# A change to a kernel

A Trainium2 kernel in raw Bass. Each change is traced through the code before it is run; then its result is given, and at the end why.

## The inputs

From the reference program:

~~~python
kernel_name = 'mk_decoder_postln_d2_seqx_r8_a5d8b7'
~~~

The reference program's inputs, by name, type and shape:

~~~text
x: float32 [8, 128, 512]
ctx_4096: float32 [8, 128, 512]
L0_attn_w1: float32 [512, 512]
L0_attn_w2: float32 [512, 512]
L0_attn_b2: float32 [512]
L0_attn_sparse_mask: float32 [512, 512]
L0_ffn_base_W: float32 [512, 512]
L0_ffn_router_W: float32 [8, 512]
L0_ffn_lora_A: float32 [8, 512, 16]
L0_ffn_lora_B: float32 [8, 16, 512]
L1_attn_in_proj_w: float32 [18560, 512]
L1_attn_conv_w: float32 [10240, 1, 4]
L1_attn_conv_b: float32 [10240]
L1_attn_dt_bias: float32 [128]
L1_attn_A_log: float32 [128]
L1_attn_D: float32 [128]
L1_attn_norm_w: float32 [8192]
L1_attn_out_proj_w: float32 [512, 8192]
L1_xattn_Wq: float32 [512, 4096]
L1_xattn_Wk: float32 [512, 1024]
L1_xattn_Wv: float32 [512, 1024]
L1_xattn_Wo: float32 [4096, 512]
L1_xattn_q_norm_w: float32 [128]
L1_xattn_k_norm_w: float32 [128]
L1_ffn_gate: float32 [8, 16]
L1_ffn_kernel: float32 [512, 512]
L1_ffn_bias: float32 [512]
L1_ffn_lora_A: float32 [16, 32, 512]
L1_ffn_lora_B: float32 [16, 512, 32]
L1_ffn_lora_A_shared: float32 [32, 512]
L1_ffn_lora_B_shared: float32 [512, 32]
~~~

## The kernel

This version passes the check below. Parts that the changes do not touch are left out, as marked.

~~~python
from contextlib import ExitStack
import concourse.bass as bass
from concourse import mybir
F32 = mybir.dt.float32
F32R = mybir.dt.float32r
ALU = mybir.AluOpType
ACT = mybir.ActivationFunctionType
AX = mybir.AxisListType
P = 128
NB = 8
S = 128
T = NB * S
D = 512
KD = D // P
# ... lines 15 to 19 left out
HM, PM, NM, GM, KM = 128, 64, 128, 8, 4
# ... lines 21 to 25 left out
WSLOT = 3
# ... lines 27 to 29 left out
HQ, HK, HD = 32, 8, 128
GQ = HQ // HK
KV = 2 * S
# ... lines 33 to 39 stand in the diff
        sb = self.keep
        self.X = sb("X", [P, NB, D])
        self.XH = sb("XH", [P, KD, T], F32R)
        self.XL = sb("XL", [P, KD, T], F32R)
# ... lines 44 to 49 left out
        self.bank = [self.pair[i // 2][:, (i % 2) * 512:(i % 2 + 1) * 512] for i in range(8)]
    def keep(self, name, shape, dt=F32):
        return self.ctx.enter_context(self.nc.sbuf_tensor(name, shape, dt))
    def sem(self, name):
        handle = self.nc.alloc_semaphore(name)
        self.sems.append(handle)
        return handle
# ... lines 57 to 60 left out
    def end_stage(self):
        self.nc.clear_and_free_semaphores(self.sems)
        self.nc.all_engine_barrier()
        self.sems = []
# ... lines 65 to 76 left out
class Attention:
# ... lines 78 to 80 left out
        self.areas = {"decay": slab, "w": slab + 4 * 2 * KD * T, "kv": slab + 4 * (2 * KD * T + 9 * D),
                      "hs": slab + 4 * (2 * KD * T + 13 * D)}
# ... lines 83 to 92 left out
        held, c.sems = c.sems, []
        self.w_in = [c.sem(f"e_w_in{i}") for i in range(4)]
# ... lines 95 to 99 left out
        self.sems, c.sems = c.sems, held
    def place(self, name, shape, dt, area, words=0):
        return self.nc.alloc_sbuf_tensor_at(name, shape, dt, offset=self.areas[area] + 4 * words)
# ... lines 103 to 118 left out
    def w_hi(self, act, m):
# ... lines 120 to 128 left out
    def w_lo(self, pool, m):
        hi, lo = self.halves(m)
# ... lines 131 to 146 left out
class NormSems:
    def __init__(self, c, tag):
        self.summed = c.sem(tag + "_norm_summed")
        self.stats = c.sem(tag + "_norm_stats")
        self.moments = c.sem(tag + "_norm_moments")
        self.vareps = c.sem(tag + "_norm_vareps")
        self.rstd = c.sem(tag + "_norm_rstd")
        self.normed = c.sem(tag + "_norm_normed")
        self.turned = c.sem(tag + "_norm_turned")
        self.hi = c.sem(tag + "_norm_hi")
        self.lo = c.sem(tag + "_norm_lo")
def norm_moments(c, v, s, b):
    v.wait_ge(s.summed, b + 1)
    v.bn_stats(c.stats[:, b, :], c.X[:, b, :]).then_inc(s.stats, 1)
    v.wait_ge(s.stats, b + 1)
    v.bn_aggr(c.moments[:, b, :], c.stats[:, b, :]).then_inc(s.moments, 1)
def norm_rstd(c, pool, s, b):
    pool.wait_ge(s.moments, b + 1)
    pool.tensor_scalar(c.rstd[:, b, :], c.moments[:, b, 1:2], 1e-5, None, ALU.add).then_inc(s.vareps, 1)
    pool.wait_ge(s.vareps, b + 1)
    pool.tensor_tensor(c.rstd[:, b, :], c.rstd[:, b, :], c.mhalf[:, 0:1], ALU.pow).then_inc(s.rstd, 1)
def norm_apply(c, v, s, b):
    v.wait_ge(s.rstd, b + 1)
    v.tensor_scalar(c.X[:, b, :], c.X[:, b, :], c.moments[:, b, 0:1], c.rstd[:, b, :],
                    ALU.subtract, ALU.mult).then_inc(s.normed, 1)
def turn(c, pe, s, b, bank, ring=1):
    pe.wait_ge(s.normed, b + 1)
    if b >= ring:
        pe.wait_ge(s.lo, b - ring + 1)
    for k in range(KD):
        last = pe.transpose(bank[:, k * P:(k + 1) * P], c.X[:, b, k * P:(k + 1) * P], c.ident[:])
    last.then_inc(s.turned, 1)
def turned_hi(c, act, s, b, bank):
    act.wait_ge(s.turned, b + 1)
    act.activation(c.XH[:, :, b * S:(b + 1) * S], bank[:, :].rearrange("p (k t) -> p k t", k=KD),
                   ACT.Copy).then_inc(s.hi, 1)
def turned_lo(c, v, s, b, bank):
    v.wait_ge(s.hi, b + 1)
    v.tensor_tensor(c.XL[:, :, b * S:(b + 1) * S], bank[:, :].rearrange("p (k t) -> p k t", k=KD),
                    c.XH[:, :, b * S:(b + 1) * S].bitcast(F32), ALU.subtract).then_inc(s.lo, 1)
def three_pass(pe, out, wh, wl, xh, xl, first, last):
    pe.matmul(out, wh, xh, start=first, stop=False)
    pe.matmul(out, wh, xl, start=False, stop=False)
    return pe.matmul(out, wl, xh, start=False, stop=last)
def sems(c, prefix, names):
    return {n: c.sem(prefix + n) for n in names.split()}
def stage_masked_dense(c, x, w1, w2t, mask, b2, identity, nxt):
    nc = c.nc
    with ExitStack() as st:
        def sb(name, shape, dt=F32):
            return st.enter_context(nc.sbuf_tensor(name, shape, dt))
# ... lines 198 to 201 left out
        A = sb("a_attn", [P, KD, D])
        AH = sb("a_attn_hi", [P, KD, D], F32R)
        AL = sb("a_attn_lo", [P, KD, D], F32R)
        Y = sb("a_y", [P, 2, D])
        x_in = [c.sem(f"a_x_in{b}") for b in range(NB)]
        w_in = [c.sem(f"a_w_in{k}") for k in range(KD)]
        const_in, mask_in, consts, next_in = (c.sem("a_" + n) for n in ("const_in", "mask_in", "consts", "next_in"))
        product, masked, attn_hi, attn_lo = (c.sem("a_" + n) for n in ("product", "masked", "attn_hi", "attn_lo"))
        dense, biased, gelu = (c.sem("a_" + n) for n in ("dense", "biased", "gelu"))
        first = NormSems(c, "a0")
        s = NormSems(c, "a")
        def x_bank(b):
            return c.bank[4 + b % 4]
        with nc.Block() as block:
            @block.sync
            def _(sp):
                for k in range(KD):
                    sp.dma_start(W1[:, k, :], w1[k * P:(k + 1) * P, :]).then_inc(w_in[k], 16)
                sp.dma_start(c.ident[:], identity).then_inc(const_in, 16)
                for b in range(NB):
                    sp.dma_start(c.X[:, b, :], x[b]).then_inc(x_in[b], 16)
                sp.dma_start(nxt["DFT"][:], nxt["dft"]).then_inc(next_in, 16)
                for b in range(NB):
                    sp.dma_start(nxt["CTX"][:, b, :], nxt["ctx"][b]).then_inc(next_in, 16)
                sp.wait_ge(next_in, 16 * (1 + NB))
            @block.scalar
            def _(act):
# ... lines 229 to 243 left out
            def _(pool):
                pool.memset(c.mhalf[:], -0.5).then_inc(consts, 1)
                pool.wait_ge(consts, 1)
                for k in range(KD):
                    pool.wait_ge(attn_hi, k + 1)
                    pool.tensor_tensor(AL[:, k, :], A[:, k, :], AH[:, k, :].bitcast(F32),
                                       ALU.subtract).then_inc(attn_lo, 1)
                for b in range(NB):
                    pool.wait_ge(gelu, b + 1)
                    pool.tensor_tensor(c.X[:, b, :], c.X[:, b, :], Y[:, b % 2, :], ALU.add).then_inc(s.summed, 1)
                    if b:
                        norm_rstd(c, pool, s, b - 1)
                norm_rstd(c, pool, s, NB - 1)
            @block.vector
            def _(v):
# ... lines 259 to 277 left out
            def _(pe):
# ... lines 279 to 337 left out
def autocorrelation_inputs(c, st, ctx, dft):
    def sb(name, shape, dt=F32):
        return st.enter_context(c.nc.sbuf_tensor(name, shape, dt))
    return dict(CTX=sb("b_ctx", [P, NB, D]), DFT=sb("b_dft", [P, 12 * P]), ctx=ctx, dft=dft)
def stage_autocorrelation(c, loaded, nxt):
    nc = c.nc
    with ExitStack() as st:
        def sb(name, shape, dt=F32):
            return st.enter_context(nc.sbuf_tensor(name, shape, dt))
# ... lines 347 to 350 left out
        R1, R2 = sb("b_less8", [P, D]), sb("b_less9", [P, D])
# ... lines 352 to 355 left out
        W = sb("b_weights", [P, 2, D])
# ... lines 357 to 367 left out
        with nc.Block() as block:
            @block.sync
            def _(sp):
                for t, src in ((nxt["A"], nxt["router_lora_a"].rearrange("(k p) n -> p k n", p=P)),
                               (nxt["W"], nxt["base_t"].rearrange("(k p) n -> p k n", p=P)),
                               (nxt["B"], nxt["lora_b"])):
                    sp.dma_start(t[:], src).then_inc(q["next_in"], 16)
                sp.wait_ge(q["next_in"], 48)
            @block.tensor
            def _(pe):
# ... lines 378 to 437 left out
            def _(act):
# ... lines 439 to 455 left out
                def exp(b):
# ... lines 457 to 494 left out
            def _(pool):
# ... lines 496 to 500 left out
                        pool.tensor_tensor(nxt["AL"][:], nxt["A"][:], nxt["AH"][:].bitcast(F32),
                                           ALU.subtract).then_inc(q["next_lo"], 1)
                    if b in (2, 3, 4, 5):
                        pool.wait_ge(q["next_hi"], b)
                        pool.tensor_tensor(nxt["WL"][:, b - 2, :], nxt["W"][:, b - 2, :],
                                           nxt["WH"][:, b - 2, :].bitcast(F32), ALU.subtract)\
                            .then_inc(q["next_lo"], 1)
            @block.vector
            def _(v):
# ... lines 510 to 586 left out
def routed_weights(c, st, base_t, router_lora_a, lora_b):
    def sb(name, shape, dt=F32):
        return st.enter_context(c.nc.sbuf_tensor(name, shape, dt))
    return dict(W=sb("c_w", [P, KD, D]), WH=sb("c_w_hi", [P, KD, D], F32R), WL=sb("c_w_lo", [P, KD, D], F32R),
                A=sb("c_a", [P, KD, NR]), AH=sb("c_a_hi", [P, KD, NR], F32R), AL=sb("c_a_lo", [P, KD, NR], F32R),
                B=sb("c_b", [P, D]), base_t=base_t, router_lora_a=router_lora_a, lora_b=lora_b)
def stage_routed_lora(c, w):
    nc = c.nc
    WH, WL, AH, AL, B = w["WH"], w["WL"], w["AH"], w["AL"], w["B"]
    with ExitStack() as st:
        def sb(name, shape, dt=F32):
            return st.enter_context(nc.sbuf_tensor(name, shape, dt))
# ... lines 599 to 602 left out
        MID, MT = sb("c_mid", [P, 2, P]), sb("c_mid_t", [P, 2, P])
# ... lines 604 to 607 left out
        def x_bank(b):
            return c.bank[ring[b % 3]]
# ... lines 610 to 612 left out
                def low(b):
                    t = slice(b * S, (b + 1) * S)
                    if b >= 2:
                        pe.wait_ge(q["mid"], b - 1)
                    for k in range(KD):
                        last = three_pass(pe, c.bank[b % 2][:, 0:NR], c.XH[:, k, t], c.XL[:, k, t],
                                          AH[:, k, :], AL[:, k, :], k == 0, k == KD - 1)
                    last.then_inc(q["low_ready"], 1)
# ... lines 621 to 657 left out
            def _(pool):
                pool.memset(L[:], NEG).then_inc(q["const"], 1)
                for b in range(NB):
                    norm_rstd(c, pool, s, b)
# ... lines 662 to 706 left out
def stage_mixer_dt(c, m, w_dt, dt_bias, a_log, params, rows):
    nc = c.nc
    with ExitStack() as st:
        def sb(name, shape, dt=F32):
            return st.enter_context(nc.sbuf_tensor(name, shape, dt))
        W = sb("d0_w", [P, KD, P])
        WH, WL = sb("d0_w_hi", [P, KD, P], F32R), sb("d0_w_lo", [P, KD, P], F32R)
        BIAS, A, NA = sb("d0_bias", [P, 1]), sb("d0_a", [P, 1]), sb("d0_neg_a", [P, 1])
        U, N, EX, LN, Z = (sb("d0_" + n, [P, T]) for n in "u n e l z".split())
        q = sems(c, "d0_", "in_ const w_hi w_lo x_ready u abs exp one log inverse rest ratio dt a neg_a decay "
                           "cut stored turned copied")
        with nc.Block() as block:
            @block.sync
            def _(sp):
                sp.dma_start(W[:], w_dt.rearrange("p (k n) -> p k n", k=KD)).then_inc(q["in_"], 16)
                sp.dma_start(BIAS[:], dt_bias.rearrange("(p o) -> p o", o=1)).then_inc(q["in_"], 16)
                sp.dma_start(A[:], a_log.rearrange("(p o) -> p o", o=1)).then_inc(q["in_"], 16)
                sp.dma_start(m["PAR"][:], params).then_inc(q["in_"], 16)
                sp.wait_ge(q["cut"], 1)
                sp.dma_start(rows, N[:]).then_inc(q["stored"], 16)
                sp.wait_ge(q["stored"], 16)
# ... lines 728 to 761 left out
            def _(pool):
                pool.memset(m["ONE2"][:], 1.0).then_inc(q["const"], 1)
                pool.memset(m["MASK"][:], 1.0).then_inc(q["const"], 1)
                pool.wait_ge(q["const"], 2)
                pool.affine_select(out=m["MASK"][:], in_=m["MASK"][:], compare_op=ALU.is_ge, fill=0.0, base=0,
                                   pattern=[[1, S]], channel_multiplier=-1).then_inc(q["const"], 1)
                pool.tensor_copy(m["DELTA"][:].rearrange("p (n t) -> p n t", t=P), c.ident[:]
                                 .rearrange("p (o t) -> p o t", o=1).broadcast_to([P, 8, P])).then_inc(q["const"], 1)
                pool.wait_ge(q["decay"], 1)
                pool.memset(N[:].rearrange("p (b t) -> p b t", b=NB)[:, :, 0:1], 0.0).then_inc(q["cut"], 1)
            @block.vector
            def _(v):
                v.wait_ge(q["w_hi"], 1)
                v.tensor_tensor(WL[:], W[:], WH[:].bitcast(F32), ALU.subtract).then_inc(q["w_lo"], 1)
# ... lines 776 to 796 left out
def stage_mixer(c, m, w_groups, wo_groups, rows, e):
    nc = c.nc
    with ExitStack() as st:
        def sb(name, shape, dt=F32):
            return st.enter_context(nc.sbuf_tensor(name, shape, dt))
        WR = e.place("d_w", [P, WSLOT, KD, P], F32, "w")
        WH = e.place("d_w_hi", [P, WSLOT, KD, P], F32R, "w", WSLOT * D)
        WL = e.place("d_w_lo", [P, WSLOT, KD, P], F32R, "w", 2 * WSLOT * D)
# ... lines 805 to 815 left out
        PC, PD, PN = sb("d_conv", [P, NCONV, KM + 1]), sb("d_d", [P, JT]), sb("d_nw", [P, JT])
        VAR, RV = sb("d_var", [P, NB]), sb("d_rstd", [P, NB])
        w_in = [c.sem(f"d_w_in{i}") for i in range(WSLOT)]
# ... lines 819 to 852 left out
        def x_bank(b):
            return c.bank[(0, 1, 4, 5)[b % 4]]
# ... lines 855 to 859 left out
        with nc.Block() as block:
            @block.sync
            def _(sp):
# ... lines 863 to 902 left out
            def _(pe):
# ... lines 904 to 1010 left out
            def _(act):
                def w_hi(g, i):
# ... lines 1013 to 1027 left out
                def evac(g, i):
                    n = conv_row(i)
                    for u in units(i):
# ... lines 1031 to 1039 left out
                        act.activation(conv_place(i)[:, t], proj_pair(i)[:, t], ACT.Identity,
                                       bias=PC[:, n, KM:KM + 1], scale=PC[:, n, KM - 1:KM]).then_inc(q["evac"], 1)
                def silu(g, i):
                    for u in units(i):
                        act.wait_ge(q["tap"], START + 3 * (g * NU + u + 1))
                        dst = conv_place(i)[:, unit_tokens(i, u)]
                        act.activation(dst, dst, ACT.Silu).then_inc(q["silu"], 1)
                def gate(g, j):
# ... lines 1048 to 1118 left out
            def _(pool):
                def w_lo(g, i):
# ... lines 1121 to 1190 left out
            def _(v):
# ... lines 1192 to 1203 left out
                def conv(g, i):
                    n = conv_row(i)
                    for u in units(i):
                        item = g * NU + u
                        dst = batches(conv_place(i)[:, unit_tokens(i, u)])
                        src = batches(proj_pair(i)[:, unit_tokens(i, u)])
# ... lines 1210 to 1222 left out
                def decay(g, j, e):
# ... lines 1224 to 1251 left out
                def acc(g, last_group):
# ... lines 1253 to 1312 left out
def layer1_mixer(c, a, e):
    nc = c.nc
    rows = nc.dram_tensor("token_decays", (GM, JT, 2 * T), F32).ap()
    with ExitStack() as st:
        def sb(name, shape):
            return st.enter_context(nc.sbuf_tensor(name, shape, F32))
        m = dict(DTT=sb("m_dt", [P, NB, HM]),
                 DELTA=e.place("m_delta", [P, 2 * HALF], F32, "kv", T), PAR=sb("m_par", [P, GM, NCONV * (KM + 1) + 2 * JT]), MASK=sb("m_mask", [P, S]),
                 ONE2=sb("m_one2", [P, 2]))
        stage_mixer_dt(c, m, a["L1_w_dt"], a["L1_attn_dt_bias"], a["L1_attn_A_log"], a["L1_params"],
                       rows.rearrange("g j (e t) -> (g j e) t", e=2))
# ... lines 1324 to 1330 stand in the diff
    with ExitStack() as st:
        def sb(name, shape, dt=F32):
            return st.enter_context(nc.sbuf_tensor(name, shape, dt))
# ... lines 1334 to 1339 stand in the diff
        WQH, WQL, WOH, WOL = e.WQH, e.WQL, e.WOH, e.WOL
        KH, KL = sb("e_k_hi", [P, 2, KV], F32R), sb("e_k_lo", [P, 2, KV], F32R)
        VH, VL = sb("e_v_hi", [P, 3, 2, HD], F32R), sb("e_v_lo", [P, 3, 2, HD], F32R)
        QN, QSQ, KSQ = sb("e_q", [P, GQ * HD]), e.place("e_q_sq", [P, GQ, HD], F32, "w", 2 * GQ * D), sb("e_k_sq", [P, 2, HD])
        QH, QL = sb("e_q_hi", [P, 2, GQ * S], F32R), sb("e_q_lo", [P, 2, GQ * S], F32R)
        KN = sb("e_k_norm", [P, 2, 2, HD])
        RK, RQ = sb("e_rk", [P, 2, 2]), sb("e_rq", [P, 2, GQ])
        PR = sb("e_probs", [P, 2, GQ, KV])
        PTH, PTL = sb("e_probs_t_hi", [P, 2, GQ * S], F32R), sb("e_probs_t_lo", [P, 2, GQ * S], F32R)
# ... lines 1349 to 1356 stand in the diff
        PT = (c.bank[4], c.bank[5])
        OB, OUT = c.bank[6], c.bank[7]
        def side(ap, kv):
            return ap[:, :].rearrange("p (s c d) -> p s c d", s=2, c=2)[:, :, kv, :]
        def tokens(n):
            return slice((n % NB) * S, (n % NB + 1) * S)
        def ahead(eng, sem, count):
            if count > 0:
                eng.wait_ge(q[sem], count)
        with nc.Block() as block:
            @block.sync
            def _(sp):
# ... lines 1369 to 1374 stand in the diff
                    kh = n // NB
                    if n % NB == 0:
                        pe.wait_ge(q["w_split"], max(e.number(kh, K_ITEM), e.number(kh, V_ITEM)) + 1)
                    if n < NB:
                        pe.wait_ge(ct["lo"], n + 1)
                    ahead(pe, "k_lo", n)
# ... lines 1381 to 1385 left out
                    last.then_inc(q["kv_proj"], 1)
                def project_q(n):
                    kh = n // NB
                    if n % NB == 0:
                        pe.wait_ge(q["w_split"], e.number(kh, GQ - 1) + 1)
# ... lines 1391 to 1395 left out
                    last.then_inc(q["q_proj"], 1)
# ... lines 1397 to 1423 left out
                def attend(n):
                    pe.wait_ge(q["v_lo"], n + 1)
                    ahead(pe, "o_lo", n)
                    for k in range(2):
                        pe.wait_ge(q["pt_lo"], 2 * n + k + 1)
# ... lines 1429 to 1431 left out
                def out(n):
                    kh = n // NB
                    if n % NB == 0:
                        pe.wait_ge(q["w_split"], e.number(kh, O_ITEM + GQ - 1) + 1)
                    pe.wait_ge(q["o_lo"], n + 1)
                    ahead(pe, "acc", n)
                    for h in range(GQ):
                        last = three_pass(pe, OUT[:, :], OH[:, h, :], OL[:, h, :], WOH[kh % 2][:, h, :],
                                          WOL[kh % 2][:, h, :], h == 0, h == GQ - 1)
# ... lines 1441 to 1447 stand in the diff
                turn_q(0)
                project_kv(1)
# ... lines 1450 to 1465 left out
                    turn_k(n + 3)
                    out(n)
# ... lines 1468 to 1485 stand in the diff
                    act.wait_ge(q["kv_proj"], n + 1)
                    ahead(act, "k_norm", n - 1)
# ... lines 1488 to 1492 left out
                    act.activation(VH[:, n % 3, :, :], side(KVB, 1), ACT.Copy).then_inc(q["v_hi"], 1)
                def k_hi(n):
                    act.wait_ge(q["k_turned"], n + 1)
                    ahead(act, "scored", GQ * (n - 1))
                    act.activation(KH[:, n % 2, :], KVB[:, 0:KV], ACT.Copy, scale=NW[:, 1:2]).then_inc(q["k_hi"], 1)
# ... lines 1498 to 1504 left out
                def q_hi(n):
                    act.wait_ge(q["q_turned"], n + 1)
                    ahead(act, "scored", GQ * (n - 1))
                    act.activation(QH[:, n % 2, :], QB[:, :], ACT.Copy, scale=NW[:, 0:1]).then_inc(q["q_hi"], 1)
                def exp(n):
# ... lines 1510 to 1512 left out
                    for h in range(GQ):
                        act.activation(PR[:, n % 2, h, :], score_bank(h), ACT.Exp, bias=NM[:, n % 2, h:h + 1],
                                       scale=RQ[:, n % 2, h:h + 1], accum_out=SUM[:, n % 2, h:h + 1])\
                           .then_inc(q["exp"], 1)
                def probs_hi(n):
                    for k in range(2):
                        act.wait_ge(q["pt_ready"], 2 * n + k + 1)
                        ahead(act, "o_ready", n)
                        act.activation(PTH[:, k, :], PT[k][:, :], ACT.Copy).then_inc(q["pt_hi"], 1)
                def o_hi(n):
                    act.wait_ge(q["o_ready"], n + 1)
                    ahead(act, "out_ready", n)
# ... lines 1525 to 1531 stand in the diff
                q_sq(0)
                q_hi(0)
                e.w_hi(act, 6)
                evac_kv(1)
                e.w_hi(act, 7)
                exp(0)
# ... lines 1538 to 1547 left out
                for n in range(U - 3):
# ... lines 1549 to 1551 left out
                    for m in keys_in(n):
                        e.w_hi(act, m)
                    probs_hi(n + 1)
                    exp(n + 2)
                    k_hi(n + 3)
# ... lines 1557 to 1573 stand in the diff
                    pool.wait_ge(q["k_var"], n + 1)
                    pool.tensor_tensor(RK[:, n % 2, :], RK[:, n % 2, :], c.mhalf[:, 0:2], ALU.pow)\
                        .then_inc(q["k_rk"], 1)
                def q_power(n):
                    pool.wait_ge(q["q_var"], n + 1)
                    pool.tensor_tensor(RQ[:, n % 2, :], RQ[:, n % 2, :], c.mhalf[:, 0:GQ], ALU.pow)\
# ... lines 1580 to 1593 left out
                for n in range(U - 3):
                    k_power(n + 3)
                    for m in keys_in(n) + weights_in(n):
                        e.w_lo(pool, m)
                    q_power(n + 3)
                    if n + 5 < NB:
# ... lines 1600 to 1607 stand in the diff
                    v.wait_ge(q["k_sq"], n + 1)
                    v.tensor_scalar(RK[:, n % 2, :], RK[:, n % 2, :], 1.0 / HD, 1e-6, ALU.mult, ALU.add)\
                     .then_inc(q["k_var"], 1)
                def v_lo(n):
                    v.wait_ge(q["v_hi"], n + 1)
                    v.tensor_tensor(VL[:, n % 3, :, :], side(KVB, 1), VH[:, n % 3, :, :].bitcast(F32),
                                    ALU.subtract).then_inc(q["v_lo"], 1)
                def k_norm(n):
                    v.wait_ge(q["k_rk"], n + 1)
                    ahead(v, "k_turned", n - 1)
                    v.tensor_tensor(KN[:, n % 2, :, :], side(KVB, 0),
                                    RK[:, n % 2, :].rearrange("p (s o) -> p s o", o=1).broadcast_to([P, 2, HD]),
                                    ALU.mult).then_inc(q["k_norm"], 1)
                def k_lo(n):
                    v.wait_ge(q["k_hi"], n + 1)
                    v.scalar_tensor_tensor(KL[:, n % 2, :], KVB[:, 0:KV], NW[:, 1:2], KH[:, n % 2, :].bitcast(F32),
                                           ALU.mult, ALU.subtract).then_inc(q["k_lo"], 1)
                def q_copy(n):
                    v.wait_ge(q["q_proj"], n + 1)
# ... lines 1627 to 1633 left out
                def q_lo(n):
                    v.wait_ge(q["q_hi"], n + 1)
                    v.scalar_tensor_tensor(QL[:, n % 2, :], QB[:, :], NW[:, 0:1], QH[:, n % 2, :].bitcast(F32),
                                           ALU.mult, ALU.subtract).then_inc(q["q_lo"], 1)
# ... lines 1638 to 1649 left out
                def softmax_sum(n):
                    x = n % 2
                    v.wait_ge(q["exp"], GQ * (n + 1))
# ... lines 1653 to 1655 left out
                    v.tensor_tensor(PR[:, x, :, :], PR[:, x, :, :],
                                    RS[:, x, :].rearrange("p (h o) -> p h o", o=1).broadcast_to([P, GQ, KV]),
                                    ALU.mult).then_inc(q["probs"], 1)
                def probs_lo(n):
                    for k in range(2):
                        v.wait_ge(q["pt_hi"], 2 * n + k + 1)
                        v.tensor_tensor(PTL[:, k, :], PT[k][:, :], PTH[:, k, :].bitcast(F32), ALU.subtract)\
                         .then_inc(q["pt_lo"], 1)
                def o_lo(n):
                    v.wait_ge(q["o_hi"], n + 1)
                    v.tensor_tensor(OL[:].rearrange("p h t -> p (h t)"), OB[:, :],
                                    OH[:].rearrange("p h t -> p (h t)").bitcast(F32), ALU.subtract)\
                     .then_inc(q["o_lo"], 1)
                def acc(n):
                    b = n % NB
                    v.wait_ge(q["out_ready"], n + 1)
                    v.tensor_tensor(c.X[:, b, :], c.X[:, b, :], OUT[:, :], ALU.add).then_inc(q["acc"], 1)
                    if n >= TAIL:
                        v.wait_ge(q["acc"], n + 1)
                        v.bn_stats(c.stats[:, b, :], c.X[:, b, :]).then_inc(s.stats, 1)
# ... lines 1676 to 1682 stand in the diff
                q_copy(0)
                k_norm(0)
                k_lo(0)
# ... lines 1686 to 1705 left out
                for n in range(U - 3):
# ... lines 1707 to 1713 left out
                    probs_lo(n + 1)
                    softmax_max(n + 2)
                    q_copy(n + 3)
                    softmax_sum(n + 2)
# ... lines 1718 to 1727 stand in the diff
                turned(1)
# ... lines 1729 to 1872 stand in the diff
        with ExitStack() as st:
            loaded = autocorrelation_inputs(c, st, a["ctx"], a["dft"])
            stage_masked_dense(c, a["x"], a["L0_attn_w1"], a["L0_attn_w2t"], a["L0_attn_sparse_mask"],
                               a["L0_attn_b2"], a["identity"], loaded)
            c.end_stage()
            weights = routed_weights(c, st, a["L0_ffn_base_t"], a["L0_ffn_low"], a["L0_ffn_lora_b"])
            if LAST >= 2:
                stage_autocorrelation(c, loaded, weights)
                c.end_stage()
            if LAST >= 3:
                stage_routed_lora(c, weights)
                c.end_stage()
        if LAST >= 4:
# ... lines 1886 to 1904 stand in the diff
    a["x"], a["ctx"] = g["x"], g["ctx_4096"]
    a["ctx_t"] = g["ctx_4096"].reshape(T, D).T
# ... lines 1907 to 1937 left out
    a["L1_ffn_sel"] = np.tile(np.eye(RL, dtype=np.float32), (P // RL, 1))
# ... lines 1939 to 1954 left out
~~~

## The check

Each version is built for the chip and then run in the instruction-level simulator with its race detector on. The run must end, and the outputs must be finite and agree with the reference within bounds. A version can fail by a data race, a semaphore race, a deadlock, NaN or inf, wrong values, a read of memory that it has not written, or a refusal by the build. The simulator fills memory that was never written with NaN and refuses most reads of bytes that still belong to an earlier tile.

## Change 1, to the kernel above

~~~diff
--- before.py
+++ after.py
@@ -33,7 +33,7 @@
 TK = NB * KV
 NL, RL = 16, 32
 START = 64
-LAST = 6
+LAST = 5
 class Core:
     def __init__(self, nc, ctx):
         self.nc, self.ctx, self.sems = nc, ctx, []
@@ -1324,7 +1324,7 @@
         c.end_stage()
         stage_mixer(c, m, a["L1_w_groups"], a["L1_wo_groups"], rows, e)
         c.end_stage()
-def stage_cross_attention(c, e):
+def stage_cross_attention(c, e, a, result):
     nc, q, ct = c.nc, e.q, e.ct
     U = HK * NB
     TAIL = U - NB
@@ -1334,6 +1334,7 @@
         CH, CL, WKH, WKL = e.CH, e.CL, e.WKH, e.WKL
         e.WQH.append(sb("e_wq_hi1", [P, GQ, KD, P], F32R))
         e.WQL.append(sb("e_wq_lo1", [P, GQ, KD, P], F32R))
+        e.areas["wo"] = nc.sbuf_base
         for x in range(2):
             e.WOH.append(sb(f"e_wo_hi{x}", [P, GQ, D], F32R))
             e.WOL.append(sb(f"e_wo_lo{x}", [P, GQ, D], F32R))
@@ -1349,8 +1350,32 @@
         OH, OL = sb("e_o_hi", [P, GQ, S], F32R), sb("e_o_lo", [P, GQ, S], F32R)
         NW = sb("e_norm_w", [P, 2])
         MX, NM, SUM, RS = (sb("e_" + n, [P, 2, GQ]) for n in "mx nm sum rs".split())
+        NT = NL * RL // P
+        R2 = 2 * RL
+        LA, LB = e.place("f_la", [P, NT, D], F32, "w"), e.place("f_lb", [P, NT, D], F32, "w", GQ * D)
+        MIX = e.place("f_mix", [P, NT, NB, RL], F32, "wo")
+        GATE = e.place("f_gate", [P, NT, NB], F32, "wo", NT * NB * RL)
+        SEL = e.place("f_sel", [P, RL], F32, "wo", NT * NB * (RL + 1))
+        AT = e.place("f_at", [P, KD, RL], F32, "wo", NT * NB * (RL + 1) + RL)
+        BIAS = e.place("f_bias", [P, D], F32, "wo", NT * NB * (RL + 1) + RL + KD * RL)
+        W = e.place("f_w", [P, KD, D], F32, "wo", GQ * D)
+        WH, WL = e.place("f_w_hi", [P, KD, D], F32R, "decay"), e.place("f_w_lo", [P, KD, D], F32R, "decay", KD * D)
+        AH = e.place("f_a_hi", [P, KD, NB, R2], F32R, "decay", 2 * KD * D)
+        AL = e.place("f_a_lo", [P, KD, NB, R2], F32R, "decay", 2 * KD * D + KD * NB * R2)
+        BT = e.place("f_bt", [R2, 2, D], F32, "kv")
+        MID = e.place("f_mid", [R2, 2, S], F32, "kv", 2 * D)
         c.sems = c.sems + e.sems
         s = NormSems(c, "e")
+        fq = sems(c, "f_", "la_in mix_in w_in bt_in mix w_hi w_lo at_hi at_lo am am_hi am_lo bt_ready bt low_ready mid "
+                           "out_ready biased stored")
+        fs = NormSems(c, "f")
+        MIX_DMAS = 1 + NT * (P // RL)
+        def low_bank(b):
+            return c.bank[6 + b % 2][0:R2, 0:S]
+        def am_bank(k):
+            return c.bank[0][:, k * NB * RL:(k + 1) * NB * RL] if k < 2 else c.bank[k][:, 0:NB * RL]
+        def x_bank(b):
+            return c.bank[(b + 1) % 2]
         KVB, QB = c.bank[0], c.bank[1]
         def score_bank(h):
             return c.bank[2 + h // 2][:, (h % 2) * KV:(h % 2 + 1) * KV]
@@ -1369,6 +1394,27 @@
                 sp.dma_start(NW[:], e.norm_w).then_inc(q["const"], 16)
                 for m in range(EARLY, HK * NI):
                     e.w_raw(sp, m)
+                sp.wait_ge(q["q_proj"], TAIL)
+                sp.dma_start(LA[:], a["L1_ffn_la"]).then_inc(fq["la_in"], 16)
+                sp.dma_start(LB[:], a["L1_ffn_lb"]).then_inc(fq["la_in"], 16)
+                sp.wait_ge(q["out_ready"], TAIL)
+                sp.dma_start(SEL[:], a["L1_ffn_sel"]).then_inc(fq["mix_in"], 16)
+                for t in range(NT):
+                    for n in range(P // RL):
+                        row = t * (P // RL) + n
+                        sp.dma_start(GATE[n * RL:(n + 1) * RL, t, :],
+                                     a["L1_ffn_gate_t"][row:row + 1, :].broadcast_to([RL, NB])).then_inc(fq["mix_in"], 16)
+                sp.dma_start(W[:], a["L1_ffn_kernel"].rearrange("(k p) n -> p k n", p=P)).then_inc(fq["w_in"], 16)
+                sp.dma_start(AT[:], a["L1_ffn_as_t"].rearrange("(k p) r -> p k r", p=P)).then_inc(fq["w_in"], 16)
+                sp.dma_start(BIAS[:], a["L1_ffn_bias"].rearrange("(o n) -> o n", o=1).broadcast_to([P, D]))\
+                  .then_inc(fq["w_in"], 16)
+                sp.wait_ge(q["kv_proj"], U)
+                for x in range(2):
+                    sp.dma_start(BT[RL:, x, :], a["L1_ffn_bs_t"]).then_inc(fq["bt_in"], 16)
+                for b in range(NB):
+                    sp.wait_ge(fs.normed, b + 1)
+                    sp.dma_start(result[b], c.X[:, b, :]).then_inc(fq["stored"], 16)
+                sp.wait_ge(fq["stored"], 16 * NB)
             @block.tensor
             def _(pe):
                 def project_kv(n):
@@ -1441,7 +1487,53 @@
                     last.then_inc(q["out_ready"], 1)
                 def turns(*batches):
                     for b in batches:
-                        turn(c, pe, s, b, c.bank[b % 2], 2)
+                        turn(c, pe, s, b, x_bank(b), 2)
+                def adapters_a(k):
+                    if k == 0:
+                        pe.wait_ge(fq["la_in"], 32)
+                        pe.wait_ge(fq["mix"], NT)
+                        pe.wait_ge(q["k_lo"], U)
+                    elif k == 2:
+                        pe.wait_ge(q["exp"], GQ * U)
+                    for n in range(NT):
+                        last = pe.matmul(am_bank(k), LA[:, n, k * P:(k + 1) * P],
+                                         MIX[:, n, :, :].rearrange("p b r -> p (b r)"), start=n == 0, stop=n == NT - 1)
+                    last.then_inc(fq["am"], 1)
+                def adapters_b(h):
+                    if h == 0:
+                        pe.wait_ge(q["pt_lo"], 2 * U)
+                    for n in range(NT):
+                        last = pe.matmul(c.bank[4 + h][:, :], MIX[:, n, 4 * h:4 * h + 4, :].rearrange("p b r -> p (b r)"),
+                                         LB[:, n, :], start=n == 0, stop=n == NT - 1)
+                    last.then_inc(fq["bt_ready"], 1)
+                def low(b):
+                    t = slice(b * S, (b + 1) * S)
+                    if b == 0:
+                        pe.wait_ge(fq["am_lo"], KD)
+                        pe.wait_ge(fq["at_lo"], KD)
+                        pe.wait_ge(q["o_lo"], U)
+                    if b == 1:
+                        pe.wait_ge(q["acc"], U)
+                    if b >= 2:
+                        pe.wait_ge(fq["mid"], b - 1)
+                    pe.wait_ge(s.lo, b + 1)
+                    for k in range(KD):
+                        last = three_pass(pe, low_bank(b), AH[:, k, b, :], AL[:, k, b, :], c.XH[:, k, t], c.XL[:, k, t],
+                                          k == 0, k == KD - 1)
+                    last.then_inc(fq["low_ready"], 1)
+                def base(b):
+                    t = slice(b * S, (b + 1) * S)
+                    bank = c.bank[2 + b % 2]
+                    if b == 0:
+                        pe.wait_ge(fq["w_lo"], KD)
+                    if b >= 2:
+                        pe.wait_ge(fs.summed, b - 1)
+                    for k in range(KD):
+                        three_pass(pe, bank[:, :], c.XH[:, k, t], c.XL[:, k, t], WH[:, k, :], WL[:, k, :], k == 0, False)
+                    pe.wait_ge(fq["mid"], b + 1)
+                    pe.wait_ge(fq["bt"], b + 1)
+                    pe.matmul(bank[:, :], MID[:, b % 2, :], BT[:, b % 2, :], start=False, stop=True)\
+                      .then_inc(fq["out_ready"], 1)
                 project_kv(0)
                 project_q(0)
                 turn_k(0)
@@ -1468,18 +1560,31 @@
                 attend(U - 3)
                 turn_q(U - 1)
                 turn_probs(U - 2)
+                adapters_a(0)
+                adapters_a(1)
                 score(U - 1)
                 pe.wait_ge(q["q_lo"], U)
-                turns(0, 1)
+                turns(0)
+                pe.wait_ge(fq["am_lo"], 2)
+                turns(1)
                 out(U - 3)
                 attend(U - 2)
+                turns(2, 3)
                 turn_probs(U - 1)
-                turns(2, 3)
+                adapters_a(2)
                 out(U - 2)
                 attend(U - 1)
+                adapters_a(3)
                 turns(4, 5)
                 out(U - 1)
+                adapters_b(0)
+                adapters_b(1)
                 turns(6, 7)
+                low(0)
+                for b in range(NB):
+                    if b + 1 < NB:
+                        low(b + 1)
+                    base(b)
             @block.scalar
             def _(act):
                 def evac_kv(n):
@@ -1525,7 +1630,20 @@
                     act.activation(OH[:].rearrange("p h t -> p (h t)"), OB[:, :], ACT.Copy).then_inc(q["o_hi"], 1)
                 def turned(*batches):
                     for b in batches:
-                        turned_hi(c, act, s, b, c.bank[b % 2])
+                        turned_hi(c, act, s, b, x_bank(b))
+                def f_at_hi():
+                    act.wait_ge(fq["w_in"], 48)
+                    act.wait_ge(q["kv_proj"], U)
+                    for k in range(KD):
+                        act.activation(AH[:, k, :, RL:], AT[:, k, :].rearrange("p (o r) -> p o r", o=1)
+                                       .broadcast_to([P, NB, RL]), ACT.Copy).then_inc(fq["at_hi"], 1)
+                def f_w_hi(*slices):
+                    for k in slices:
+                        act.activation(WH[:, k, :], W[:, k, :], ACT.Copy).then_inc(fq["w_hi"], 1)
+                def am_hi(k):
+                    act.wait_ge(fq["am"], max(k + 1, 2))
+                    act.activation(AH[:, k, :, 0:RL], am_bank(k).rearrange("p (b r) -> p b r", b=NB), ACT.Copy)\
+                       .then_inc(fq["am_hi"], 1)
                 act.wait_ge(q["const"], 16)
                 evac_kv(0)
                 k_hi(0)
@@ -1557,17 +1675,34 @@
                     q_sq(n + 3)
                     for m in weights_in(n):
                         e.w_hi(act, m)
+                f_at_hi()
+                f_w_hi(0, 1)
                 o_hi(U - 3)
                 q_hi(U - 1)
                 probs_hi(U - 2)
+                am_hi(0)
+                am_hi(1)
                 exp(U - 1)
                 turned(0, 1)
+                f_w_hi(2, 3)
                 o_hi(U - 2)
+                turned(2, 3)
                 probs_hi(U - 1)
-                turned(2, 3)
+                am_hi(2)
                 o_hi(U - 1)
+                am_hi(3)
                 turned(4, 5)
                 turned(6, 7)
+                for b in range(NB):
+                    if b == 0:
+                        act.wait_ge(fq["bt_in"], 32)
+                    act.wait_ge(fq["bt_ready"], b // 4 + 1)
+                    if b >= 2:
+                        act.wait_ge(fq["out_ready"], b - 1)
+                    act.activation(BT[0:RL, b % 2, :], c.bank[4 + b // 4][(b % 4) * RL:(b % 4 + 1) * RL, :],
+                                   ACT.Copy).then_inc(fq["bt"], 1)
+                    act.wait_ge(fq["low_ready"], b + 1)
+                    act.activation(MID[:, b % 2, :], low_bank(b), ACT.Copy).then_inc(fq["mid"], 1)
             @block.gpsimd
             def _(pool):
                 def k_power(n):
@@ -1600,8 +1735,27 @@
                         e.ctx_lo(pool, n + 5)
                     if n >= TAIL:
                         norm_rstd(c, pool, s, n - TAIL)
-                for n in range(U - 3, U):
-                    norm_rstd(c, pool, s, n - TAIL)
+                def f_w_lo(*slices):
+                    for k in slices:
+                        pool.wait_ge(fq["w_hi"], k + 1)
+                        pool.tensor_tensor(WL[:, k, :], W[:, k, :], WH[:, k, :].bitcast(F32), ALU.subtract)\
+                            .then_inc(fq["w_lo"], 1)
+                def bias(b):
+                    if b == 0:
+                        pool.wait_ge(fq["w_in"], 48)
+                    pool.wait_ge(s.turned, b + 1)
+                    pool.tensor_tensor(c.X[:, b, :], c.X[:, b, :], BIAS[:], ALU.add).then_inc(fq["biased"], 1)
+                f_w_lo(0, 1)
+                norm_rstd(c, pool, s, 5)
+                f_w_lo(2, 3)
+                norm_rstd(c, pool, s, 6)
+                norm_rstd(c, pool, s, 7)
+                for b in range(3):
+                    bias(b)
+                for b in range(NB):
+                    if b + 3 < NB:
+                        bias(b + 3)
+                    norm_rstd(c, pool, fs, b)
             @block.vector
             def _(v):
                 def k_var(n):
@@ -1676,7 +1830,23 @@
                         v.wait_ge(s.stats, b + 1)
                         v.bn_aggr(c.moments[:, b, :], c.stats[:, b, :]).then_inc(s.moments, 1)
                 def turned(b):
-                    turned_lo(c, v, s, b, c.bank[b % 2])
+                    turned_lo(c, v, s, b, x_bank(b))
+                def f_mix():
+                    v.wait_ge(fq["mix_in"], 16 * MIX_DMAS)
+                    for t in range(NT):
+                        v.tensor_tensor(MIX[:, t, :, :], SEL[:].rearrange("p (o r) -> p o r", o=1).broadcast_to([P, NB, RL]),
+                                        GATE[:, t, :].rearrange("p (b o) -> p b o", o=1).broadcast_to([P, NB, RL]),
+                                        ALU.mult).then_inc(fq["mix"], 1)
+                def f_at_lo():
+                    for k in range(KD):
+                        v.wait_ge(fq["at_hi"], k + 1)
+                        v.tensor_tensor(AL[:, k, :, RL:], AT[:, k, :].rearrange("p (o r) -> p o r", o=1)
+                                        .broadcast_to([P, NB, RL]), AH[:, k, :, RL:].bitcast(F32), ALU.subtract)\
+                         .then_inc(fq["at_lo"], 1)
+                def am_lo(k):
+                    v.wait_ge(fq["am_hi"], max(k + 1, 2))
+                    v.tensor_tensor(AL[:, k, :, 0:RL], am_bank(k).rearrange("p (b r) -> p b r", b=NB),
+                                    AH[:, k, :, 0:RL].bitcast(F32), ALU.subtract).then_inc(fq["am_lo"], 1)
                 v.wait_ge(q["const"], 16)
                 k_var(0)
                 v_lo(0)
@@ -1718,10 +1888,15 @@
                     k_lo(n + 3)
                     acc(n)
                     q_var(n + 3)
+                    if n == U - 6:
+                        f_mix()
+                f_at_lo()
                 o_lo(U - 3)
                 norm_apply(c, v, s, 4)
                 q_lo(U - 1)
                 probs_lo(U - 2)
+                am_lo(0)
+                am_lo(1)
                 softmax_max(U - 1)
                 turned(0)
                 softmax_sum(U - 1)
@@ -1729,144 +1904,28 @@
                 acc(U - 3)
                 o_lo(U - 2)
                 norm_apply(c, v, s, 5)
-                probs_lo(U - 1)
                 turned(2)
                 turned(3)
+                probs_lo(U - 1)
+                am_lo(2)
                 acc(U - 2)
                 o_lo(U - 1)
                 norm_apply(c, v, s, 6)
+                am_lo(3)
                 turned(4)
                 turned(5)
                 acc(U - 1)
                 norm_apply(c, v, s, 7)
                 turned(6)
                 turned(7)
-def stage_mixed_lora(c, kern, bias, gate, sel, lora_a, lora_b, a_shared_t, b_shared_t, out):
-    nc = c.nc
-    NT = NL * RL // P
-    R2 = 2 * RL
-    with ExitStack() as st:
-        def sb(name, shape, dt=F32):
-            return st.enter_context(nc.sbuf_tensor(name, shape, dt))
-        W = sb("f_w", [P, KD, D])
-        WH, WL = sb("f_w_hi", [P, KD, D], F32R), sb("f_w_lo", [P, KD, D], F32R)
-        BIAS = sb("f_bias", [P, D])
-        GATE, SEL = sb("f_gate", [P, NT, NB]), sb("f_sel", [P, RL])
-        MIX = sb("f_mix", [P, NT, NB, RL])
-        LA, LB = sb("f_la", [P, NT, D]), sb("f_lb", [P, NT, D])
-        AT = sb("f_at", [P, KD, R2])
-        ATF = sb("f_a", [P, KD, NB, R2])
-        BT = sb("f_bt", [R2, 2, D])
-        MID = sb("f_mid", [R2, 2, S])
-        q = sems(c, "f_", "in_ la_in mix_in mix w_hi w_lo am adapters bt_ready bt low_ready mid out_ready "
-                          "biased stored bs_in")
-        s = NormSems(c, "f")
-        with nc.Block() as block:
-            @block.sync
-            def _(sp):
-                sp.dma_start(SEL[:], sel).then_inc(q["mix_in"], 16)
-                sp.dma_start(LA[:], lora_a).then_inc(q["la_in"], 16)
-                for dst, src in ((AT[:, :, RL:], a_shared_t.rearrange("(k p) r -> p k r", p=P)),
-                                 (W[:], kern.rearrange("(k p) n -> p k n", p=P)),
-                                 (BIAS[:], bias.rearrange("(o n) -> o n", o=1).broadcast_to([P, D]))):
-                    sp.dma_start(dst, src).then_inc(q["in_"], 16)
-                for x in range(2):
-                    sp.dma_start(BT[RL:, x, :], b_shared_t).then_inc(q["bs_in"], 16)
-                for b in range(NB):
-                    sp.wait_ge(s.normed, b + 1)
-                    sp.dma_start(out[b], c.X[:, b, :]).then_inc(q["stored"], 16)
-                sp.wait_ge(q["stored"], 16 * NB)
-            n_in = 16 * 4
-            @block.tensor
-            def _(pe):
-                pe.wait_ge(q["mix"], NT)
-                pe.wait_ge(q["la_in"], 16)
-                for k in range(KD):
-                    for t in range(NT):
-                        last = pe.matmul(c.bank[k][:, 0:NB * RL], LA[:, t, k * P:(k + 1) * P],
-                                         MIX[:, t, :, :].rearrange("p b r -> p (b r)"), start=t == 0, stop=t == NT - 1)
-                    last.then_inc(q["am"], 1)
-                pe.wait_ge(q["adapters"], 1)
-                pe.wait_ge(q["w_lo"], 1)
-                pe.wait_ge(q["bs_in"], 32)
-                def low(b):
-                    t = slice(b * S, (b + 1) * S)
-                    if b:
-                        pe.wait_ge(q["mid"], b)
-                    for k in range(KD):
-                        pe.matmul(c.bank[6][0:R2, 0:S], ATF[:, k, b, :], XF[:, k, t], start=k == 0, stop=False)
-                        last = pe.matmul(c.bank[6][0:R2, 0:S], ATF[:, k, b, :], XG[:, k, t], start=False,
-                                         stop=k == KD - 1)
-                    last.then_inc(q["low_ready"], 1)
-                XF, XG = c.XH[:].bitcast(F32), c.XL[:].bitcast(F32)
-                for h in range(2):
-                    for n in range(NT):
-                        last = pe.matmul(c.bank[4 + h][:, :], MIX[:, n, 4 * h:4 * h + 4, :].rearrange("p b r -> p (b r)"),
-                                         LB[:, n, :], start=n == 0, stop=n == NT - 1)
-                    last.then_inc(q["bt_ready"], 1)
-                low(0)
-                for b in range(NB):
-                    t = slice(b * S, (b + 1) * S)
-                    if b + 1 < NB:
-                        low(b + 1)
-                    bank = c.bank[2 * (b % 2)]
-                    if b >= 2:
-                        pe.wait_ge(q["biased"], b - 1)
-                    for k in range(KD):
-                        three_pass(pe, bank[:, :], c.XH[:, k, t], c.XL[:, k, t], WH[:, k, :], WL[:, k, :], k == 0, False)
-                    pe.wait_ge(q["mid"], b + 1)
-                    pe.wait_ge(q["bt"], b + 1)
-                    pe.matmul(bank[:, :], MID[:, b % 2, :], BT[:, b % 2, :], start=False, stop=True)\
-                      .then_inc(q["out_ready"], 1)
-            @block.scalar
-            def _(act):
-                for t in range(NT):
-                    for n in range(P // RL):
-                        act.dma_start(GATE[n * RL:(n + 1) * RL, t, :],
-                                     gate[t * (P // RL) + n:t * (P // RL) + n + 1, :].broadcast_to([RL, NB])
-                                     ).then_inc(q["mix_in"], 16)
-                act.dma_start(LB[:], lora_b).then_inc(q["in_"], 16)
-                act.wait_ge(q["in_"], n_in)
-                act.activation(WH[:], W[:], ACT.Copy).then_inc(q["w_hi"], 1)
-                for b in range(NB):
-                    act.wait_ge(q["bt_ready"], b // 4 + 1)
-                    if b >= 2:
-                        act.wait_ge(q["out_ready"], b - 1)
-                    if b < 2:
-                        act.wait_ge(q["bs_in"], 32)
-                    act.activation(BT[0:RL, b % 2, :], c.bank[4 + b // 4][(b % 4) * RL:(b % 4 + 1) * RL, :],
-                                   ACT.Copy).then_inc(q["bt"], 1)
-                    act.wait_ge(q["low_ready"], b + 1)
-                    act.activation(MID[:, b % 2, :], c.bank[6][0:R2, 0:S], ACT.Copy).then_inc(q["mid"], 1)
-            @block.gpsimd
-            def _(pool):
-                for b in range(NB):
-                    norm_rstd(c, pool, s, b)
-            @block.vector
-            def _(v):
-                v.wait_ge(q["mix_in"], 16 * (1 + NT * (P // RL)))
-                for t in range(NT):
-                    v.tensor_tensor(MIX[:, t, :, :], SEL[:].rearrange("p (o r) -> p o r", o=1).broadcast_to([P, NB, RL]),
-                                    GATE[:, t, :].rearrange("p (b o) -> p b o", o=1).broadcast_to([P, NB, RL]),
-                                    ALU.mult).then_inc(q["mix"], 1)
-                v.wait_ge(q["w_hi"], 1)
-                v.tensor_tensor(WL[:], W[:], WH[:].bitcast(F32), ALU.subtract).then_inc(q["w_lo"], 1)
-                v.wait_ge(q["in_"], n_in)
-                for k in range(KD):
-                    v.wait_ge(q["am"], k + 1)
-                    v.tensor_copy(ATF[:, k, :, 0:RL], c.bank[k][:, 0:NB * RL].rearrange("p (b r) -> p b r", b=NB))
-                    last = v.tensor_copy(ATF[:, k, :, RL:], AT[:, k, RL:].rearrange("p (o r) -> p o r", o=1)
-                                         .broadcast_to([P, NB, RL]))
-                last.then_inc(q["adapters"], 1)
                 for b in range(NB):
                     if b:
-                        norm_apply(c, v, s, b - 1)
-                    v.wait_ge(q["out_ready"], b + 1)
-                    v.tensor_tensor(c.X[:, b, :], c.X[:, b, :], c.bank[2 * (b % 2)][:, :], ALU.add).then_inc(q["biased"], 1)
-                    v.wait_ge(q["biased"], b + 1)
-                    v.tensor_tensor(c.X[:, b, :], c.X[:, b, :], BIAS[:], ALU.add).then_inc(s.summed, 1)
-                    norm_moments(c, v, s, b)
-                norm_apply(c, v, s, NB - 1)
+                        norm_apply(c, v, fs, b - 1)
+                    v.wait_ge(fq["biased"], b + 1)
+                    v.wait_ge(fq["out_ready"], b + 1)
+                    v.tensor_tensor(c.X[:, b, :], c.X[:, b, :], c.bank[2 + b % 2][:, :], ALU.add).then_inc(fs.summed, 1)
+                    norm_moments(c, v, fs, b)
+                norm_apply(c, v, fs, NB - 1)
 def program(nc, a, outs):
     with ExitStack() as ctx:
         c = Core(nc, ctx)
@@ -1886,19 +1945,7 @@
             attention = Attention(c, a["ctx_t"], a["L1_w_heads"], a["L1_qk_norm_w"])
             layer1_mixer(c, a, attention)
         if LAST >= 5:
-            stage_cross_attention(c, attention)
-            c.end_stage()
-        if LAST >= 6:
-            stage_mixed_lora(c, a["L1_ffn_kernel"], a["L1_ffn_bias"], a["L1_ffn_gate_t"], a["L1_ffn_sel"],
-                             a["L1_ffn_la"], a["L1_ffn_lb"], a["L1_ffn_as_t"], a["L1_ffn_bs_t"], outs[0])
-        if LAST < 6:
-            dump = c.sem("dumped")
-            with nc.Block() as block:
-                @block.sync
-                def _(sp):
-                    for b in range(NB):
-                        sp.dma_start(outs[0][b], c.X[:, b, :]).then_inc(dump, 16)
-                    sp.wait_ge(dump, 16 * NB)
+            stage_cross_attention(c, attention, a, outs[0])
 def layout(inputs, np):
     g = {k: np.asarray(v) for k, v in inputs.items()}
     a = {}
~~~

### Trace

1. The hunks, in order.
- `LAST` 6→5. `stage_cross_attention` gains `a, result`.
- `e.areas["wo"] = nc.sbuf_base`, taken just before the WOH/WOL pairs.
- New overlays: LA, LB on "w"; MIX, GATE, SEL, AT, BIAS, W on "wo"; WH, WL, AH, AL on "decay"; BT, MID on "kv". New sems `fq`, `fs`. `am_bank` uses banks 0, 2, 3; `low_bank` uses 6, 7; `x_bank(b)` is bank (b+1)%2.
- SP: loads gated by `q_proj`, `out_ready` and `kv_proj`; stores of `result`.
- PE: `adapters_a`, `adapters_b`, `low`, `base`; turns reordered.
- ACT: `f_at_hi`, `f_w_hi`, `am_hi`, BT/MID loop. Pool: `f_w_lo`, `bias`. DVE: `f_mix`, `f_at_lo`, `am_lo`, final loop.
- `stage_mixed_lora`, the dump and two `end_stage`-guarded calls go.

2. Sizes of the overlays, in words. LA and LB are 4·512 = 2048 each, so "w" 0..4096; QSQ starts at `2 * GQ * D` = 4096, and "w" is 9·512 = 4608 long. On "wo": MIX 1024, GATE 32, SEL 32, AT 128, BIAS 512, total 1728 < 2048; W fills 2048..4096. So the overlays cover WOH[0] and WOL[0] only. On "decay": WH 0..2048, WL ..4096, AH 4·8·64 = 2048 ..6144, AL ..8192 = 2·KD·T. On "kv": 1024 + 256 of 2048. Nothing overlaps inside these areas.

3. Is WOH[0] still live when SEL lands? U = 64, TAIL = 56. `out(n)` reads `WOH[kh % 2]`; kh = 6 covers n = 48..55 and kh = 7 uses slot 1. `sp.wait_ge(q["out_ready"], TAIL)` means `out(55)` is complete. DVE writes MIX only after `mix_in` reaches 16·17, and there are 1 + 4·4 = 17 such DMAs. The slot is dead by then.

4. LA and LB: `e.WQH.append(sb("e_wq_hi1"...))` makes slot 1 separate, and QSQ's offset after 2·GQ·D fits slot 0 living in "w"; its declaration is left out. `q_proj` ≥ 56 means `project_q(55)`, the last kh = 6 reader, is done. On that reading the gate is the right one.

5. "decay" and "kv": CH, CL and the K/V weights are read by `project_kv`. ACT waits `kv_proj` ≥ 64 in `f_at_hi` before any WH or AH write; Pool's WL follows `w_hi`, DVE's AL follows `at_hi`. SP waits `kv_proj` ≥ U before BT. MID and BT[0:32] come from ACT, which already passed its wait. All ordered.

6. Bank 0: does `adapters_a(0)` hit a KVB reader? It waits `k_lo` ≥ 64. `k_lo` follows `k_hi`, which follows `k_turned`, and v_lo and k_norm precede it on DVE's queue; the Trainium skill states VectorE is strict FIFO. Two groups share the bank: the second `start` clears written-bits of the first, but the first is finished, and the Trainium skill says bits are cleared, not data. `am_hi` waits `max(k + 1, 2)`, so no ACT read meets PE's second group, and `am_lo` also waits for two, so ACT and DVE do not meet either.

7. Bank 0 then takes turn 1: `pe.wait_ge(fq["am_lo"], 2)` stands before `turns(1)`. Bank 1 takes turn 0 after `q_lo` ≥ 64. Turn 2 waits `s.lo` ≥ 1 and turn 3 ≥ 2, matching ring 2. Banks 2 and 3: `adapters_a(2)` waits `exp` ≥ 256; softmax_max precedes exp through NM. `base(0)` and `base(1)` reuse them behind `am_lo` ≥ 4, tested in `low(0)`. Banks 4 and 5 wait `pt_lo` ≥ 128. Bank 6 waits `o_lo` ≥ 64, bank 7 `acc` ≥ 64.

8. Could the tail deadlock? PE reaches `adapters_a(0)` after turn_probs(62); `mix` came from DVE at n = 58, needing only out(55). ACT: f_at_hi, w_hi, o_hi(61), q_hi(63), probs_hi(62), then `am_hi` with am = 2. DVE: o_lo(61), norm_apply(4), q_lo(63), probs_lo(62), `am_lo(0..1)`, softmax_max(63), which needs score(63), issued right after the adapters. PE's turns(0), turns(1) need normed 2, applied in DVE's loop (lines left out; norm_apply(4) is next outside it). out(61) needs o_lo 62, done. turns(2,3) need lo 1 and 2: DVE's turned(0), turned(1) follow ACT's turned after exp(63). No cycle there.

9. Onward: turn_probs(63), adapters_a(2), out(62) needs o_lo 63, given by DVE before turned(2). attend(63) needs probs_lo(63), which DVE places after turned(2), turned(3); PE issued those turns earlier. DVE acc(62) needs out(62), already issued. norm_apply(6) needs Pool's rstd 7 after `f_w_lo(2, 3)`, fed by w_hi 4 on ACT before o_hi(62). am_lo(3) needs adapters_a(3), after attend(63), which does not need am_lo(3). out(63) needs o_lo(63), ahead of am_lo(3). turn 7 needs norm_apply(7) after acc(63), after out(63). It all drains.

10. Final loop. Trip 0: low(0), low(1); base(0) waits mid 1, bt 1. Trip 2: low(3) waits mid 2; ACT's b = 2 waits `fq["out_ready"]` ≥ 1, protecting MID and BT slot 0; base(2) waits summed ≥ 1. Trip 7: base(7) waits summed 6, mid 8. BT and MID slots and both bank pairs are covered, and `bt_in` ≥ 32 precedes `bt`.

11. X: Pool's `bias(b)` waits `s.turned` ≥ b+1, so the transposes have read X[b]; DVE waits `biased` before its add. rstd, stats and moments of batch b are rewritten only after fs.summed b+1, later than norm_apply(s, b) on DVE. The removed block's separate bias add is replaced, not lost. XH is overwritten only after exp(63), past project_q(63).

12. Operands: GpSimd touches only SBUF (in `f_w_lo` and `bias`: W, WH, WL, X, BIAS). DVE reads one PSUM input at most in `am_lo` and the final add. The F32R inputs AH, AL, WH, WL are written as F32R by ACT, DVE or Pool. LA, LB, MIX, MID, BT stay fp32, as matmul pairs of one kind. AH as a 64-column stationary operand gives 64 output partitions starting at 0, matching `low_bank`. Names: the old f_ tensors and semaphores are deleted, so none repeats. `fq` and `fs` add 19 + 9 semaphores; the total is not formable, and it must fit in the 256 on the core, of which some are reserved.

13. Weighing: no printed line leaves an access open. The riskiest new access is the pair of adapter products in bank 0 while K and turn data share it; `k_lo` ≥ U before and `am_lo` ≥ 2 after close it. Residual doubt lies in the left-out placements of slot 0 in "w" and "kv". The forecast is a pass.

Verdict before the run: it passes the check (chance of passing: 81 in 100).

### Result

The version passed the check. It also gave the right result on a Trainium2 chip.

## Why change 1 passed

A near version failed with a data race:

~~~text
PsumBankConflict: PSUM bank conflict (core 0): Activation READ(pair0) and the earlier PE WRITE(pair0) both use PSUM bank 0, partitions 0-31, and nothing orders them: the earlier instruction is PE instruction #12380 and engine Activation is only synchronized with PE instructions through #12376.
Prior Instruction I-18895 :  PE Matmult out=[dt.float32@pair0_set+256:[[1024, 128], [1, 256]]] in=[dt.float32@f_mix_12530_set+768:[[1024, 128], [1, 256]], dt.float32@f_la_12528_set+1664:[[2048, 128], [1, 128]]] start_tensor_calc=False stop_tensor_calc=True tile_size=(128, 128) tile_position=(0, 0)  update:S[f_am]++1
[cut]
~~~

From that version to this one:

~~~diff
--- before.py
+++ after.py
@@ -1372,5 +1372,5 @@
         MIX_DMAS = 1 + NT * (P // RL)
         def low_bank(b):
-            return c.bank[6][0:R2, (b % 2) * S:(b % 2 + 1) * S]
+            return c.bank[6 + b % 2][0:R2, 0:S]
         def am_bank(k):
             return c.bank[0][:, k * NB * RL:(k + 1) * NB * RL] if k < 2 else c.bank[k][:, 0:NB * RL]
@@ -1513,4 +1513,6 @@
                         pe.wait_ge(fq["at_lo"], KD)
                         pe.wait_ge(q["o_lo"], U)
+                    if b == 1:
+                        pe.wait_ge(q["acc"], U)
                     if b >= 2:
                         pe.wait_ge(fq["mid"], b - 1)
@@ -1640,5 +1642,5 @@
                         act.activation(WH[:, k, :], W[:, k, :], ACT.Copy).then_inc(fq["w_hi"], 1)
                 def am_hi(k):
-                    act.wait_ge(fq["am"], k + 1)
+                    act.wait_ge(fq["am"], max(k + 1, 2))
                     act.activation(AH[:, k, :, 0:RL], am_bank(k).rearrange("p (b r) -> p b r", b=NB), ACT.Copy)\
                        .then_inc(fq["am_hi"], 1)
@@ -1843,5 +1845,5 @@
                          .then_inc(fq["at_lo"], 1)
                 def am_lo(k):
-                    v.wait_ge(fq["am_hi"], k + 1)
+                    v.wait_ge(fq["am_hi"], max(k + 1, 2))
                     v.tensor_tensor(AL[:, k, :, 0:RL], am_bank(k).rearrange("p (b r) -> p b r", b=NB),
                                     AH[:, k, :, 0:RL].bitcast(F32), ALU.subtract).then_inc(fq["am_lo"], 1)
~~~

Bank 0 could break most easily. `am_bank` puts the k = 0 and k = 1 products into its two 256-column halves, and PE issues `adapters_a(0)` and `adapters_a(1)` back to back. `am_hi` closes this with `act.wait_ge(fq["am"], max(k + 1, 2))`: ACT reads nothing of bank 0 until both groups are complete. `am_lo`, with the same maximum on `am_hi`, keeps DVE out until ACT has finished both reads.

The near version had `k + 1` in both waits. Its message names `Activation READ(pair0)` against a PE Matmult I-18895 writing `pair0_set+256`, with `update:S[f_am]++1`. That is the last matmul of the second group. ACT was synchronised through PE instruction #12376, and the write is #12380: `NT` = 4 matmuls later, one group. So `am_hi(0)` could read the first half while PE still wrote the other.

The deciding rule is that two engines must not touch one bank and quadrant unordered, even at different columns. The message and the Trainium skill's PSUM page agree on it; the page gives a collision error and wrong reads on trn2. With only `am_hi` mended, `am_lo(0)` would likely meet the ACT read of `am_hi(1)` (not run).

The trace in hindsight. The forecast was right. Step 6 decided it: it quoted `max(k + 1, 2)` and tied it to PE's second group and to the ACT and DVE reads.

Step 13 is incomplete: "`k_lo` ≥ `U` before and `am_lo` ≥ 2 after close it" holds against the K and turn data, but not between PE's second group and ACT's read of the first. The near version's diff leaves both lines alone and it still raced; the maximum in `am_hi`, quoted in step 6, closes that.

Step 1 is false: "two `end_stage`-guarded calls go". One `c.end_stage()` and the `stage_mixed_lora` call go; `stage_cross_attention` stays with new arguments.

The word sums, the 17 DMAs and the 19 + 9 semaphores recount correctly. Steps 4, 5 and 8 rested partly on left-out lines (weight slots, the DVE loop); the pass settles those and the semaphore total.

To carry over. When a change packs two matmul groups, issued back to back, into one PSUM bank and quadrant, check that the first reader's wait counts the last group written to that bank, not only its own, and that a second reading engine waits for the first engine's last read there.
